# A change to a kernel

A Trainium2 kernel in raw Bass. Each change is traced through the code before it is run; then its result is given, and at the end why.

## The inputs

The reference program's inputs, by name, type and shape:

~~~text
L0_attn_x: float32 [4, 1024, 256]
L0_attn_Wq: float32 [256, 256]
L0_attn_Wk: float32 [256, 256]
L0_attn_Wv: float32 [256, 256]
L0_attn_Wg: float32 [256, 16]
L0_attn_bg: float32 [16]
L0_attn_Wo: float32 [256, 256]
L0_attn_bo: float32 [256]
L0_ffn_gate_w: float32 [8, 256]
L0_ffn_w_gate: float32 [8, 256, 176]
L0_ffn_w_up: float32 [8, 256, 176]
L0_ffn_w_down: float32 [8, 176, 256]
L0_ffn_shgate_w: float32 [256]
L0_ffn_shw_gate: float32 [256, 352]
L0_ffn_shw_up: float32 [256, 352]
L0_ffn_shw_down: float32 [352, 256]
~~~

## The kernel

This version passes the check below. Parts that the changes do not touch are left out, as marked.

~~~python
import concourse.bass as bass
from concourse import mybir
from collections import namedtuple
from contextlib import ExitStack
import numpy as np
F32 = mybir.dt.float32
F32R = mybir.dt.float32r
U32 = mybir.dt.uint32
I32 = mybir.dt.int32
ALU = mybir.AluOpType
ACT = mybir.ActivationFunctionType
AX = mybir.AxisListType
B, L, D = 4, 1024, 256
HEADS, DH = 16, 16
E, HE, HS = 8, 176, 352
P = 128
KD = D // P
GT = 4
GN = GT * P
NT = B * L // P
NG = NT // GT
# ... lines 22 to 27 stand in the diff
SLOTS = 2 * NT + E - 1
ROWS = B * L
ES = ROWS + P
RW = D + 2
PADS = 2 * E - 1
HALF = GN // 2
HJ = (P, P, HS - 2 * P)
# ... lines 35 to 37 left out
C_ID = 0
# ... lines 39 to 41 left out
C_CAUSAL = C_FIRST
C_ONES = C_CAUSAL + P
C_BLOCK = C_ONES + P
C_ROPE = C_BLOCK + 8 * VW
C_PAR = C_ROPE + CB * 16
C_TOK = C_PAR + 2
# ... lines 48 to 50 left out
C_ALL = C_ROW + E
def constants():
    c = np.zeros((P, C_ALL), np.float32)
    p = np.arange(P)
    c[:, C_ID:C_ID + P] = np.eye(P)
    c[:, C_IOTA:C_IOTA + P] = np.arange(P)
# ... lines 57 to 59 left out
    c[:, C_BLOCK:C_BLOCK + 8 * VW] = (p[:, None] // DH) == (np.arange(8 * VW)[None, :] // VW)
    half = DH // 2
    inv = (np.float32(1.0) / np.float32(10000.0) ** (np.arange(half, dtype=np.float32) / np.float32(half))).astype(np.float32)
    ang = (np.arange(L, dtype=np.float32)[:, None] * inv[None, :]).astype(np.float32)
    tab = np.concatenate([np.cos(ang), np.sin(ang)], 1).astype(np.float32)
    c[:, C_ROPE:C_ROPE + CB * 16] = tab.reshape(CB, P, 16).transpose(1, 0, 2).reshape(P, CB * 16)
    c[:, C_PAR] = (p // DH) % 2 == 0
    c[:, C_PAR + 1] = (p // DH) % 2 == 1
    c[:, C_TOK:C_TOK + NT + PADS] = 2 * (np.arange(NT + PADS)[None, :] * P + p[:, None])
    c[:, C_OWN:C_OWN + GT] = (p[:, None] // 32) == np.arange(GT)[None, :]
# ... lines 70 to 76 stand in the diff
    v = ap.unsqueeze(axis)
    s = list(v.shape)
    s[axis] = n
    return v.broadcast_to(s)
Use = namedtuple("Use", "bank n full")
# ... lines 82 to 88 stand in the diff
A_SLOT = (0, 2)
YGD = 4
def getr(table, key):
    return table.setdefault(key, [])
class Plan:
    def __init__(self):
        self.steps, self.at, self.norms = [], {}, []
        self.uses, self.fulls = [0] * 8, [0] * 8
        self.turn = {}
# ... lines 98 to 102 left out
    def take(self, key, kind="T"):
        ring = RINGS[self.phase][kind]
        k = self.turn.get((self.phase, kind), 0)
        self.turn[self.phase, kind] = k + 1
        b = ring[k % len(ring)]
        self.at[key] = Use(b, self.uses[b], self.fulls[b])
        self.uses[b] += 1
        self.fulls[b] += kind not in ("PY", "O")
    def add(self, name, *a):
        self.steps.append((name, a))
# ... lines 113 to 120 left out
    def xt(self, r, k):
        self.take(("xt", r, k))
        self.add("xt", r, k)
        self.add("xt_low", r, k)
    def rout(self, r):
        self.take(("rout", r))
        self.add("rout", r)
        self.add("top", r)
    def before(self, f, g):
        r = getr(self.rs, (f, g))
        slot = SLOT_OF[f][g]
        return [lambda: (r.append(self.norm("F", g, f, slot, ("gu", f, g, 1, 2))), self.add("stats", r[0])),
                lambda: self.add("scale", r[0], 0), lambda: self.add("scale", r[0], 1)]
    def route(self, f, g):
        r = getr(self.rs, (f, g))
        return ([lambda: self.xt(r[0], 0), lambda: self.xt(r[0], 1), lambda: self.rout(r[0]), lambda: self.add("weights", r[0]),
                 lambda: (self.take(("rank", r[0])), self.add("rank", r[0])), lambda: self.add("place", r[0])]
# ... lines 138 to 254 left out
        before = self.before(f, g + 3) if g + 3 < NG else [lambda: None] * 3
# ... lines 256 to 264 left out
    def attention(self, fill):
# ... lines 266 to 274 left out
        for g in range(NG):
            r = []
            first = 4 * g
# ... lines 278 to 280 left out
            for k in range(KD):
                put(late, first - 5 + k, lambda r=r, k=k: (self.take(("xt", r[0], k)), self.add("xt", r[0], k)))
                put(end, first - 5 + k, lambda r=r, k=k: self.add("xt_low", r[0], k))
            put(late, first - 3, lambda r=r, g=g: self.beta(r[0], g))
            put(late, first - 2, lambda g=g: self.decay(g))
            put(end, first - 3, lambda g=g: (self.add("beta_tanh", g), self.add("beta_decay", g)))
# ... lines 287 to 315 left out
        for n in range(-10, NT + 2):
            if n == -2:
# ... lines 318 to 322 left out
                self.phase = "attend"
            if fill:
                fill.pop(0)()
            self.chunk(n, early.get(n, []), late.get(n, []), end.get(n, []))
    def beta(self, r, g):
        self.take(("beta", g))
        self.add("beta", r, g)
    def decay(self, g):
        self.take(("decay", g))
# ... lines 332 to 356 stand in the diff
        if here:
            if n < NT - B:
                self.take(("ds", n), "D")
# ... lines 360 to 367 stand in the diff
            self.take(("wo", n - 1))
            self.add("wo", n - 1)
# ... lines 370 to 377 stand in the diff
    n, m = len(first), len(second)
    done = 0
    for k, s in enumerate(first):
        s()
        while done * n < (k + 1) * m and done < m:
            second[done]()
# ... lines 384 to 386 left out
def run(plan, parts):
    for name, a in plan.steps:
        if name in parts:
            parts[name](*a)
def build(nc, x_d, wq_d, wk_d, wv_d, wg_d, bg_d, wo_d, bo_d, gw_d, eg_d, eu_d, ed_d, sgw_d, sg_d, su_d, sd_d, c_d, rows_d, y_d, out_d):
    plan = Plan()
    at, units, norms = plan.at, plan.unit_key, [Norm(*n) for n in plan.norms]
    ctx = ExitStack()
    with ctx:
        def sb(name, shape, dt=F32):
            return ctx.enter_context(nc.sbuf_tensor(name, shape, dt))
        def sem(name):
            return ctx.enter_context(nc.semaphore(name))
        X = sb("X", [P, NT, D])
        CN = sb("CN", [P, C_ALL])
# ... lines 402 to 411 left out
        HBG = sb("HBG", [HEADS, 1])
# ... lines 413 to 438 left out
        with nc.sbuf_tensor("MEMR", [P, SIZE], F32R) as MEMR:
            pass
        MEM = sb("MEM", [P, SIZE])
        def zone(a, b):
            top = [a]
            def part(n, dt=F32):
                x = top[0]
                top[0] += n
                assert top[0] <= b, (top, b)
                return MEM[:, x:x + n] if dt == F32 else MEMR[:, x:x + n]
            return part
        part = zone(0, ZN)
        XT = [[part(KD * GN, F32R).rearrange("p (k n) -> p k n", k=KD) for _ in range(2)] for _ in range(5)]
        part = zone(ZN, ZH)
        XN = [part(GT * RW).rearrange("p (c d) -> p c d", c=GT) for _ in range(3)]
        part = zone(ZH, ZT)
        HH = [part(HALF, F32R) for _ in range(3)]
        HL = [part(HALF, F32R) for _ in range(3)]
        TH = [part(HALF) for _ in range(2)]
        part = zone(3 * SLOTW, ZN)
        STG = [part(1408) for _ in range(2)]
        part = zone(ZT, ZT + 1536)
        CMPE = part((SLOTS + 1) * E).rearrange("p (j e) -> p j e", e=E)
        TILES, CUM, LEAP = (part(E) for _ in range(3))
        SRCF = part(SLOTS + 1)[0:1, :]
        FILL = part(RW + PADS - 1)
        part = zone(ZT + 1536, SIZE)
        HOT = part(2 * GT * E).rearrange("p (k t e) -> p k t e", k=2, e=E)
        TMP = part(2 * GT * E).rearrange("p (k t e) -> p k t e", k=2, e=E)
        MX, PB = (part(GT * E).rearrange("p (t e) -> p t e", e=E) for _ in range(2))
        RUN = part((NT + 1) * E).rearrange("p (t e) -> p t e", e=E)
        part = zone(ZN, SIZE)
        XG = [part(RW) for _ in range(4)]
        YS = [part(D) for _ in range(3)]
        TE = [part(HE) for _ in range(2)]
        H = [part(2 * P) for _ in range(2)]
        XGR, HTR = ([[part(D, F32R).rearrange("p (k t) -> p k t", k=2) for _ in range(2)] for _ in range(2)] for _ in range(2))
        part = zone(ZN, ZN + 2 * GT * D)
        YG2 = [part(2 * D) for _ in range(YGD)]
# ... lines 478 to 487 stand in the diff
        PT = [part(2 * GT).rearrange("p (a c) -> p a c", a=2) for _ in range(3)]
        DN, RD = part(HEADS), part(HEADS)
        part = zone(ZH - GT * RW, ZH)
        QM = [part(4 * P).rearrange("p (a o t) -> p a o t", a=2, o=2) for _ in range(2)]
# ... lines 492 to 499 stand in the diff
        PS = [PSA[:, k * 512:(k + 1) * 512] for k in range(8)]
        SCORES = PSA[:, 0:4 * 512].rearrange("p (b i t) -> p b i t", b=4, i=4)
        ident = CN[:, C_ID:C_ID + P]
        causal = CN[:, C_CAUSAL:C_CAUSAL + P]
        ones = CN[:, C_ONES:C_ONES + P]
# ... lines 505 to 511 stand in the diff
        s_x = [sem(f"x{g}_loaded") for g in range(NG)]
        s_stage = [sem(f"stage{k}_loaded") for k in range(2)]
        s_whi = sem("weight_high")
        s_wlo = [sem(f"stage{k}_split") for k in range(2)]
        s_prep, s_wready, s_clear = sem("router_cleared"), sem("router_split"), sem("rest_cleared")
        s_var, s_pow, s_rstd, s_xn, s_xh = sem("var"), sem("pow"), sem("rstd"), sem("xn"), sem("xt_high")
        s_xst = [sem(f"xn{k}_stored") for k in range(3)]
        s_zero, s_blank, s_fill, s_yidx = sem("filler_cleared"), sem("filler_ready"), sem("fillers_stored"), sem("result_rows")
        s_gap, s_e2, s_hot = sem("gap"), sem("top2_tanh"), sem("members")
        s_th, s_hh, s_hl, s_hv, s_dn = sem("gate_tanh"), sem("hidden_high"), sem("hidden_low"), sem("hidden_low_vector"), sem("down_done")
        s_pos, s_ends, s_slots, s_eid = sem("rows_ready"), sem("expert_ends"), sem("slots_ready"), sem("expert_ids")
        s_fetch = [sem(f"fetch{k}_done") for k in range(4)]
        s_xgh, s_te, s_hth, s_pads = sem("expert_x_high"), sem("expert_tanh"), sem("expert_h_high"), sem("pads_cleared")
        s_ys = [sem(f"y{k}_stored") for k in range(3)]
# ... lines 526 to 532 stand in the diff
        y_view = [y[0:2 * ROWS, :].rearrange("(t p k) d -> p t (k d)", p=P, k=2) for y in y_d]
        block = ctx.enter_context(nc.Block())
        def fresh(eng, key):
            u = at[key]
            if u.n > 0:
                eng.wait_ge(s_free[u.bank], u.n)
            return PS[u.bank]
        def ready(eng, key):
            u = at[key]
            eng.wait_ge(s_full[u.bank], u.full + 1)
            return PS[u.bank]
        def taken(eng, key):
            u = at[key]
            eng.wait_ge(s_free[u.bank], u.n + 1)
        def full(key):
            return s_full[at[key].bank]
        def free(key):
            return s_free[at[key].bank]
# ... lines 551 to 576 left out
        def targets(W, which):
            if which == 0:
                return [w[:, :, :, :].rearrange("p a k n -> p (a k n)") for w in W]
            if which == 1:
                return [w[:, 0:2, :].rearrange("p t d -> p (t d)") for w in W]
# ... lines 582 to 596 left out
        for k, (ld, _) in enumerate(pieces):
# ... lines 598 to 616 left out
        def low_done(eng, m):
            eng.wait_ge(s_hl if plan.low[m] == "pool" else s_hv, lows(plan.low[m], m) + 1)
# ... lines 619 to 622 left out
        def _(sp):
            sp.dma_start(X[:, 0:GT, :], x_view[:, 0]).then_inc(s_x[0], 16)
            sp.dma_start(CN[:, 0:C_FIRST], c_d[:, 0:C_FIRST]).then_inc(s_const, 16)
            def load(k):
# ... lines 627 to 643 left out
                if k == 1:
                    sp.dma_start(CN[:, C_FIRST:C_ALL], c_d[:, C_FIRST:C_ALL]).then_inc(s_tables, 16)
# ... lines 646 to 648 left out
            def slots(f):
# ... lines 650 to 654 left out
                for e, end in enumerate(ends):
                    sp.dma_start(rows_d[f][bass.ds(end, P), :], FILL[:, e:e + RW]).then_inc(s_fill, 16)
            def fetch(f, j):
                if j == 0:
# ... lines 659 to 662 left out
                    sp.wait_ge(s_dn, plan.units_by[f])
# ... lines 664 to 669 left out
                sp.dma_start(XG[j % 4], rows_d[f][bass.ds(row, P), :]).then_inc(s_fetch[j % 4], 16)
# ... lines 671 to 687 left out
        def _(pool):
# ... lines 689 to 696 left out
            def split(k):
# ... lines 698 to 704 left out
            def stats(r):
# ... lines 706 to 708 left out
                nc.gpsimd.tensor_tensor(RS[:, :], VE[:, :], CN[:, C_HALF:C_HALF + GT], ALU.pow).then_inc(s_pow, 1)
                pool.wait_ge(s_pow, r + 1)
                nc.gpsimd.tensor_tensor(NB[:, :], NM[:, :], RS[:, :], ALU.mult).then_inc(s_rstd, 1)
# ... lines 712 to 731 left out
            def hidden(m, j):
                h = HJ[j]
                if plan.low[m] != "pool":
# ... lines 735 to 739 left out
            def expert_x(f, j):
                if j == 0:
                    pool.wait_ge(s_dn, plan.units_by[f])
# ... lines 743 to 751 left out
            def expert_down(f, j):
                taken(pool, ("y", f, j))
                pool.wait_ge(s_yidx, f * SLOTS + j + 1)
                pool.indirect_dma_start(out=y_d[f], out_offset=bass.IndirectOffsetOnAxis(ap=YIDX[:, j % 8:j % 8 + 1], axis=0),
                                        in_=YS[j % 3], in_offset=None).then_inc(s_ys[j % 3], 16)
            def attend_start():
# ... lines 758 to 764 stand in the diff
                nc.gpsimd.tensor_tensor(RC, RC, RT, ALU.add).then_inc(s_ro, 1)
            def scale_v(n):
                va = VA[n % 3]
                idec = IDEC[n // GT % 2][:, n % GT, :]
                if n % GT == 0:
                    taken(pool, ("decay", n // GT))
                pool.wait_ge(s_vc, n + 1)
# ... lines 772 to 790 stand in the diff
            act.wait_ge(s_small, 80)
            a(WR[:, :, 0:NR], R32[:, :, :], ACT.Copy).then_inc(s_whi, 1)
            def split(k):
                act.wait_ge(s_stage[k % 2], arrive[k])
                if k == 2 + E // 2:
                    act.wait_ge(s_clear, 1)
                for rows, x, y, W, which in pieces[k][1]:
                    a(targets(W, which)[0], STG[k % 2][0:rows, x:y], ACT.Copy).then_inc(s_whi, 1)
            def scale(r, half):
                n = norms[r]
                if half == 0:
                    act.wait_ge(s_rstd, r + 1)
                    if n.kind == "F" and n.f == 1 and n.xn == 2:
                        act.wait_ge(s_sc, 4 * NT)
                    if n.used is not None:
                        ready(act, ("xt", n.used, KD - 1))
                        act.wait_ge(s_xst[n.xn], stored(r, n.xn))
                for c in range(2 * half, 2 * half + 2):
                    last = a(XN[n.xn][:, c, 0:D], X[:, n.g * GT + c, :], ACT.Identity, bias=NB[:, c:c + 1], scale=RS[:, c:c + 1])
                if half == 1:
                    last.then_inc(s_xn, 1)
            def xt(r, k):
                n = norms[r]
                t = ready(act, ("xt", r, k))
                if k == 0 and n.before is not None:
                    ready(act, n.before)
                a(XT[n.slot][0][:, k, :], t[:, :], ACT.Copy).then_inc(s_xh, 1)
            def top(r):
# ... lines 819 to 821 left out
                a(GTH[:, :], GAP[:, :], ACT.Tanh, scale=0.5)
                a(SGT[:, :], LG[:, :, E], ACT.Tanh, scale=0.5).then_inc(s_e2, 1)
            def gate_up(f, g, slot, hf, j, m):
                h = HJ[j]
                t = ready(act, ("gu", f, g, hf, j))
                if f == 1 and m == first_unit:
                    ready(act, ("wo", NT - 1))
# ... lines 829 to 831 left out
            def hidden(m, j):
                h = HJ[j]
                taken(act, units[m])
                if m >= 3:
                    act.wait_ge(s_dn, m - 2)
                a(HH[m % 3][0:h, :], TH[m % 2][0:h, :], ACT.Copy).then_inc(s_hh, 1)
            def expert_x(f, j):
                t = ready(act, ("xg", f, j))
                if j >= 2:
                    ready(act, ("g", f, j - 2))
                a(XGR[j % 2][0][:, :, :], t[:, 0:D].rearrange("p (k t) -> p k t", k=KD), ACT.Copy).then_inc(s_xgh, 1)
            def expert_up(f, j):
                t = ready(act, ("g", f, j))
                if j >= 2:
                    taken(act, ("g", f, j - 2))
                a(TE[j % 2], t[:, 0:HE], ACT.Silu).then_inc(s_te, 1)
            def expert_turn(f, j):
                t = ready(act, ("ht", f, j))
                if j >= 2:
                    ready(act, ("y", f, j - 2))
                a(HTR[j % 2][0][:, :, :], t[:, 0:D].rearrange("p (k t) -> p k t", k=2), ACT.Copy).then_inc(s_hth, 1)
            def expert_down(f, j):
                t = ready(act, ("y", f, j))
# ... lines 855 to 857 left out
                a(YS[j % 3], t[:, 0:D], ACT.Copy).then_inc(free(("y", f, j)), 1)
            def beta_tanh(g):
                t = ready(act, ("beta", g))
                if g == 0:
                    act.wait_ge(s_start, 1)
                else:
                    act.wait_ge(s_dp, g)
                for c in range(GT):
                    last = a(BT[32 * c:32 * c + HEADS, :], t[0:HEADS, c * P:(c + 1) * P], ACT.Tanh, bias=HBG[:, 0:1], scale=0.5)
                last.then_inc(free(("beta", g)), 1)
# ... lines 868 to 874 stand in the diff
                taken(act, ("v", n))
                act.sem_inc(s_vc, 1)
            def phi_exp(n):
                act.wait_ge(s_ro, n + 1)
                a(RT, RC, ACT.Relu, scale=-1.0).then_inc(s_rl, 1)
                act.wait_ge(s_rl, n + 1)
                a(RT, RT, ACT.Exp, scale=-1.0).then_inc(s_ex, 1)
# ... lines 882 to 908 stand in the diff
        def _(dve):
            v = nc.vector
            v.memset(R32[:, :, :], 0.0).then_inc(s_prep, 1)
            dve.wait_ge(s_small, 80)
            v.tensor_scalar(HBG[:, :], HBG[:, :], 0.5, None, ALU.mult)
            dve.wait_ge(s_whi, 1)
# ... lines 915 to 917 left out
            def split(k):
                stage = STG[k % 2]
                for i, (rows, a, b, W, which) in enumerate(pieces[k][1]):
                    if low_engine(k, i) != "dve":
                        continue
                    hi, lo = targets(W, which)
                    dve.wait_ge(s_whi, high_by(k) + i + 2)
                    v.tensor_tensor(lo, stage[0:rows, a:b], hi.bitcast(F32), ALU.subtract).then_inc(s_wlo[k % 2], 1)
            def stats(r):
# ... lines 927 to 940 left out
                v.tensor_scalar(NM[:, :], MV[:, :, 0], -1.0, None, ALU.mult).then_inc(s_var, 1)
# ... lines 942 to 946 left out
            def xt_low(r, k):
                n = norms[r]
                dve.wait_ge(s_xh, r * KD + k + 1)
                t = PS[at["xt", r, k].bank]
                v.tensor_tensor(XT[n.slot][1][:, k, :], t[:, :], XT[n.slot][0][:, k, :].bitcast(F32), ALU.subtract).then_inc(free(("xt", r, k)), 1)
            def top(r):
                n = norms[r]
                tiles = slice(n.g * GT, (n.g + 1) * GT)
                t = ready(dve, ("rout", r))[:, 0:GT * 2 * NR].rearrange("p (c a e) -> p c a e", c=GT, a=2)
# ... lines 956 to 960 left out
                v.tensor_tensor(LG[:, :, :], t[:, :, 0, :], LG[:, :, :], ALU.add).then_inc(free(("rout", r)), 1)
# ... lines 962 to 991 left out
            def gate_up(f, g, slot, hf, j, m):
# ... lines 993 to 995 left out
                v.tensor_tensor(TH[m % 2][0:h, :], t[0:h, HALF:2 * HALF], TH[m % 2][0:h, :], ALU.mult).then_inc(free(("gu", f, g, hf, j)), 1)
            def hidden(m, j):
# ... lines 998 to 1004 left out
            def shared_add(f, g, hf, m):
# ... lines 1006 to 1011 left out
                last.then_inc(free(("py", f, g, hf)), 1)
            def place(r):
# ... lines 1014 to 1016 left out
                v.tensor_tensor(PB, t[:, 0:GT * E].rearrange("p (t e) -> p t e", e=E), bc(CN[:, C_ROW:C_ROW + E], 1, GT), ALU.add).then_inc(free(("rank", r)), 1)
# ... lines 1018 to 1023 left out
            def slots(f):
                t = ready(dve, ("count", f))
                v.scalar_tensor_tensor(NEI[:, :], t[0:1, 0:E], 1.0, CN[0:1, C_ROW:C_ROW + E], ALU.add, ALU.add).then_inc(s_ends, 1)
                v.tensor_scalar(TILES, t[:, 0:E], 63.5, 1.0 / P, ALU.add, ALU.mult).then_inc(free(("count", f)), 1)
# ... lines 1028 to 1043 left out
                v.scalar_tensor_tensor(SRC[:, :], iota[0:1, 0:SLOTS + 1], float(P), SRCF, ALU.mult, ALU.add).then_inc(s_slots, 1)
            def expert_x(f, j):
                dve.wait_ge(s_xgh, f * SLOTS + j + 1)
                t = PS[at["xg", f, j].bank]
                v.tensor_tensor(XGR[j % 2][1][:, :, :], t[:, 0:D].rearrange("p (k t) -> p k t", k=KD), XGR[j % 2][0][:, :, :].bitcast(F32),
                                ALU.subtract).then_inc(free(("xg", f, j)), 1)
            def expert_up(f, j):
                t = PS[at["g", f, j].bank]
# ... lines 1052 to 1054 left out
                if j >= 2:
                    ready(dve, ("ht", f, j - 2))
                h = H[j % 2]
                v.tensor_tensor(h[:, 0:P], t[:, HE:HE + P], TE[j % 2][:, 0:P], ALU.mult)
                v.tensor_tensor(h[:, P:2 * P].rearrange("p (a n) -> p a n", a=2)[:, :, 0:REST], bc(t[:, HE + P:2 * HE], 1, 2),
                                bc(TE[j % 2][:, P:HE], 1, 2), ALU.mult).then_inc(free(("g", f, j)), 1)
            def expert_turn(f, j):
                dve.wait_ge(s_hth, f * SLOTS + j + 1)
                t = PS[at["ht", f, j].bank]
                v.tensor_tensor(HTR[j % 2][1][:, :, :], t[:, 0:D].rearrange("p (k t) -> p k t", k=2), HTR[j % 2][0][:, :, :].bitcast(F32),
                                ALU.subtract).then_inc(free(("ht", f, j)), 1)
            def combine(f, i):
# ... lines 1067 to 1069 left out
                for k in range(2):
                    settle()
                    last = v.scalar_tensor_tensor(X[:, i, :], y[:, (1 - k) * D:(2 - k) * D], W12[:, k, i:i + 1], X[:, i, :], ALU.mult, ALU.add)
# ... lines 1073 to 1076 left out
            def beta_decay(g):
                taken(dve, ("beta", g))
                v.tensor_scalar(BT, BT, 0.5, 0.5, ALU.mult, ALU.add)
                settle()
                v.tensor_scalar(BT, BT, BETA_MIN, BETA_MAX, ALU.max, ALU.min)
                settle()
                v.tensor_tensor_scan(DP, BT, BT, 1.0, ALU.mult, ALU.min)
                settle()
                v.tensor_scalar(EN, CN[:, C_OWN:C_OWN + GT], DP[:, P - 1:P], None, ALU.mult).then_inc(s_dp, 1)
            def decay(g):
                t = ready(dve, ("decay", g))
                if g >= 2:
# ... lines 1089 to 1095 stand in the diff
                t = ready(dve, ("qk", n))[:, :].rearrange("p (h a d) -> p h a d", a=2, d=8)
                if n == 0:
                    dve.wait_ge(s_tables, 16)
                tb = rope[:, n // B, :]
                rc = RC.rearrange("p (h a d) -> p h a d", a=2, d=8)
                rt = RT.rearrange("p (h a d) -> p h a d", a=2, d=8)
                cos = bc(bc(tb[:, 0:8], 1, 2), 1, 2 * HEADS)
                settle()
                v.tensor_tensor(rc, t, cos, ALU.mult)
                sin = bc(tb[:, 8:16], 1, 2 * HEADS)
                v.scalar_tensor_tensor(rt[:, :, 0, :], t[:, :, 1, :], -1.0, sin, ALU.mult, ALU.mult)
                v.tensor_tensor(rt[:, :, 1, :], t[:, :, 0, :], sin, ALU.mult).then_inc(free(("qk", n)), 1)
            def phi(n):
                dve.wait_ge(s_ex, n + 1)
# ... lines 1110 to 1129 stand in the diff
                v.tensor_tensor(X[:, n, :], t[:, 0:D], X[:, n, :], ALU.add).then_inc(free(("wo", n)), 1)
# ... lines 1131 to 1137 stand in the diff
            PASSES = ((0, 0), (0, 1), (1, 0))
            def split_done(k):
                pe.wait_ge(s_wlo[k % 2], low_by(k))
            def xt(r, k):
                t = fresh(pe, ("xt", r, k))
                if k == 0:
                    pe.wait_ge(s_xn, r + 1)
                for c in range(GT):
                    last = nc.tensor.transpose(t[:, c * P:(c + 1) * P], XN[norms[r].xn][:, c, k * P:(k + 1) * P], ident)
                last.then_inc(full(("xt", r, k)), 1)
            def rout(r):
                n = norms[r]
                t = fresh(pe, ("rout", r))
                for k in range(KD):
                    taken(pe, ("xt", r, k))
                if r == 0:
                    pe.wait_ge(s_wready, 1)
                for c in range(GT):
                    o = c * 2 * NR
                    for k in range(KD):
                        for a in range(2):
                            w = (2 - a) * NR
                            last = mm(t[:, o:o + w], XT[n.slot][a][:, k, c * P:(c + 1) * P], WR[:, k, 0:w],
                                      start=k == 0 and a == 0, stop=k == KD - 1 and a == 1, skip_group_check=True)
                last.then_inc(full(("rout", r)), 1)
            def gate_up(f, g, slot, hf, j, m):
                h = HJ[j]
                key = ("gu", f, g, hf, j)
                t = fresh(pe, key)
                if f == 0 and g == 0 and hf == 0 and j == 0:
                    split_done(0)
                for w in range(2):
                    i = 0
                    for k in range(KD):
                        for a, b in PASSES:
                            last = mm(t[0:h, w * HALF:(w + 1) * HALF], SGU[b][:, w, k, j * P:j * P + h],
                                      XT[slot][a][:, k, hf * HALF:(hf + 1) * HALF], start=i == 0, stop=i == 3 * KD - 1, skip_group_check=True)
                            i += 1
                last.then_inc(full(key), 1)
            def down(f, g, hf, j, m):
                h = HJ[j]
                t = PS[at["py", f, g, hf].bank]
                if j == 0:
                    fresh(pe, ("py", f, g, hf))
# ... lines 1182 to 1189 left out
            def rank(r):
# ... lines 1191 to 1197 left out
                mm(o, ones, RUN[:, n.g * GT:(n.g + 1) * GT, :], start=False, stop=True).then_inc(full(("rank", r)), 1)
            def count(f):
                t = fresh(pe, ("count", f))
                mm(t[:, 0:E], ones, RUN[:, NT, :], start=True, stop=True).then_inc(full(("count", f)), 1)
            def expert_x(f, j):
# ... lines 1203 to 1206 left out
                last.then_inc(full(("xg", f, j)), 1)
            ids = {}
            def expert_up(f, j):
# ... lines 1210 to 1222 left out
                last.then_inc(full(("g", f, j)), 1)
            def expert_turn(f, j):
# ... lines 1225 to 1228 left out
                last.then_inc(full(("ht", f, j)), 1)
            def expert_down(f, j):
                e = ids[f, j]
                t = fresh(pe, ("y", f, j))
                taken(pe, ("ht", f, j))
                ht = HTR[j % 2]
                o = t[:, 0:D]
                for i, (a, b) in enumerate(PASSES):
                    mm(o, ht[a][:, 0, :], ED[b][:, bass.ds(e, 1), :], start=i == 0, stop=False)
                mm(o, ht[0][0:DUP + REST, 1, :], ER[0:DUP + REST, bass.ds(e, 1), :], start=False, stop=False)
                mm(o, ht[1][0:DUP + REST, 1, :], ER[0:DUP + REST, bass.ds(e, 1), :], start=False, stop=True).then_inc(full(("y", f, j)), 1)
            def beta(r, g):
                t = fresh(pe, ("beta", g))
                for k in range(KD):
                    taken(pe, ("xt", r, k))
# ... lines 1244 to 1247 left out
                for k in range(KD):
                    for a, b in PASSES:
                        last = mm(t[0:HEADS, :], WP[b][:, k, 3 * D:QKV], XT[A_SLOT[g % 2]][a][:, k, :], start=n == 0, stop=n == 3 * KD - 1)
                        n += 1
                last.then_inc(full(("beta", g)), 1)
            def decay(g):
                t = fresh(pe, ("decay", g))
                pe.wait_ge(s_dp, g + 1)
                nc.tensor.transpose(t[:, 0:P], DP, ident)
                for a in range(2):
                    o = P + a * GT
                    last = mm(t[:, o:o + GT], CN[:, C_EXP + a * P:C_EXP + (a + 1) * P], EN, start=True, stop=True, skip_group_check=True)
                last.then_inc(full(("decay", g)), 1)
            def proj(n):
                c = n % GT
                for key, n0, n1 in ((("qk", n), 0, 2 * D), (("v", n), 2 * D, 3 * D)):
                    t = fresh(pe, key)
                    i = 0
                    for k in range(KD):
                        for a, b in PASSES:
                            last = mm(t[:, 0:n1 - n0], XT[A_SLOT[n // GT % 2]][a][:, k, c * P:(c + 1) * P], WP[b][:, k, n0:n1], start=i == 0, stop=i == 3 * KD - 1)
                            i += 1
                    last.then_inc(full(key), 1)
            def turn(n):
                t = fresh(pe, ("turn", n))
                pe.wait_ge(s_qk, n + 1)
                for b in range(4):
                    last = nc.tensor.transpose(t[:, b * P:(b + 1) * P], QK[n % 2][:, b * P:(b + 1) * P], ident)
                last.then_inc(full(("turn", n)), 1)
            def scores(n):
                taken(pe, ("turn", n))
# ... lines 1279 to 1285 stand in the diff
                        last = mm(PS[b][:, a * 2 * P:(a + 1) * 2 * P], KT[n % 2][row:row + 32, a, :], QM[n % 2][row:row + 32, a, :, :],
                                  start=True, stop=True, skip_group_check=True)
                        if a == 1:
                            last.then_inc(s_sc, 1)
            def state(n):
                t = fresh(pe, ("ds", n))
                for a in range(2):
# ... lines 1293 to 1319 stand in the diff
                last.then_inc(full(("wo_turn", n)), 1)
            def wo(n):
                t = fresh(pe, ("wo", n))
                taken(pe, ("wo_turn", n))
                if n == 0:
                    pe.wait_ge(s_wo, 16)
                for k in range(KD):
                    last = mm(t[:, 0:D], YT[:, k, :], WO[:, k, :], start=k == 0, stop=k == KD - 1)
                last.then_inc(full(("wo", n)), 1)
# ... lines 1329 to 1345 stand in the diff
    arrays["in_constants"] = c
    args.append(nc.dram_tensor("in_constants", c.shape, F32, kind="ExternalInput").ap())
    args.append([nc.dram_tensor(f"expert_rows{f}", (E * ES + (E - 1) * P, RW), F32).ap() for f in range(2)])
    args.append([nc.dram_tensor(f"expert_out{f}", (2 * ROWS + 2 * P * PADS, D), F32).ap() for f in range(2)])
    args.append(nc.dram_tensor("out", (B, L, D), F32, kind="ExternalOutput").ap())
    build(nc, *args)
    r = _run(nc, [arrays], core_ids=[0])
    return r.results[0]["out"]
~~~

## The check

Each version is built for the chip and then run in the instruction-level simulator with its race detector on. The run must end, and the outputs must be finite and agree with the reference within bounds. A version can fail by a data race, a semaphore race, a deadlock, NaN or inf, wrong values, a read of memory that it has not written, or a refusal by the build. The simulator fills memory that was never written with NaN and refuses most reads of bytes that still belong to an earlier tile.

## Change 1, to the kernel above

~~~diff
--- before.py
+++ after.py
@@ -22,6 +22,8 @@
 CB = L // P
 NR = E + 2
 VW = DH + 2
+VP = 32
+NATURAL = [8 * a + 2 * b + o for a in range(2) for o in range(2) for b in range(4)]
 QKV = 3 * D + HEADS
 LN_EPS, DEN_EPS = 1e-5, 1e-6
 BETA_MIN, BETA_MAX = 0.8, 0.9995
@@ -70,7 +72,7 @@
     c[:, C_ROW:C_ROW + E] = np.arange(E) * ES - 1
     for q in range(P):
         if q % 32 < HEADS:
-            h = q % 32
+            h = NATURAL[q % 32]
             c[q, C_EXP + h * DH:C_EXP + (h + 1) * DH] = 1.0
     return c
 def bc(ap, axis, n):
@@ -82,7 +84,7 @@
 Norm = namedtuple("Norm", "kind g f slot before xn used")
 RINGS = {"feed": dict(T=(0, 1, 2), GU=(3, 4, 5), PY=(6, 7)),
          "experts": dict(T=(0, 1, 2, 3, 4), G=(5, 6, 7)),
-         "attend": dict(T=(5, 6, 7), O=(4,), W=(0,), D=(1,))}
+         "attend": dict(T=(5, 6, 7), O=(4,), R=(4,), W=(0,), D=(1,))}
 AHEAD = 2
 LAG = 3
 SLOT_OF = ((0, 1, 2, 0, 1, 2, 0, 1), (0, 2, 1, 3, 4, 0, 2, 1))
@@ -332,25 +334,31 @@
         self.add("decay", g)
     def chunk(self, n, early, late, end):
         here, new, old = 0 <= n < NT, 0 <= n + AHEAD < NT, 0 <= n - 1 < NT
-        if 0 <= n - 2 < NT:
-            self.add("wo_add", n - 2)
         if here:
             self.at["scores", n] = tuple(self.uses[:4])
             self.add("scores", n)
-            for h in range(2):
-                self.add("mask", n, h)
+            self.add("mask", n)
         if 0 <= n + 1 < NT:
             self.take(("turn", n + 1))
             self.add("turn", n + 1)
+        if old:
+            self.take(("back", n - 1), "R")
+            self.add("back", n - 1)
+            self.add("attend", n - 1)
+        if here:
+            self.add("select", n)
         if new:
             self.take(("qk", n + AHEAD))
             self.take(("v", n + AHEAD))
             self.add("proj", n + AHEAD)
         for s in early:
             s()
+        if 0 <= n - 2 < NT:
+            self.add("wo_add", n - 2)
         if here:
             self.take(("o", n), "O")
-            self.add("values", n, 0)
+            self.add("values", n)
+            self.add("ocopy", n)
         if old:
             self.take(("wo_turn", n - 1), "W")
             self.add("wo_turn", n - 1)
@@ -360,8 +368,6 @@
                 self.add("state", n)
         if new:
             self.add("phi_exp", n + AHEAD)
-        if here:
-            self.add("values", n, 1)
         for s in late:
             s()
         if old:
@@ -370,8 +376,6 @@
         if new:
             self.add("scale_v", n + AHEAD)
             self.add("phi", n + AHEAD)
-        if here:
-            self.add("attend", n)
         for s in end:
             s()
 def mix(first, second, between):
@@ -478,10 +482,12 @@
         part = zone(3 * SLOTW, ZN)
         RC, RT = part(2 * D), part(2 * D)
         QK = [part(2 * D) for _ in range(2)]
-        VA = [part(HEADS * VW).rearrange("p (h d) -> p h d", d=VW) for _ in range(3)]
+        VF = [part(HEADS * VW + VP - VW) for _ in range(3)]
+        VA = [f[:, 0:HEADS * VW].rearrange("p (h d) -> p h d", d=VW) for f in VF]
         YG1 = [part(2 * D) for _ in range(2)]
         part = zone(ZT, ZT + 1536)
-        QT, KT = ([part(2 * P).rearrange("p (a t) -> p a t", a=2) for _ in range(2)] for _ in range(2))
+        KT = [part(2 * P).rearrange("p (a t) -> p a t", a=2) for _ in range(2)]
+        OT = part(4 * P)
         BT, DP = part(P), part(P)
         EN = part(GT)
         IDEC = [part(GT * HEADS).rearrange("p (c h) -> p c h", c=GT) for _ in range(2)]
@@ -492,8 +498,8 @@
         part = zone(SLOTW, 2 * SLOTW)
         AM = [part(8 * P).rearrange("p (b i t) -> p b i t", b=2, i=4) for _ in range(2)]
         part = zone(ZH, ZT)
-        U = [part(16 * VW).rearrange("p (a n) -> p a n", a=2) for _ in range(B)]
-        DS = part(16 * VW).rearrange("p (a n) -> p a n", a=2)
+        UF = [part(HEADS * VW + VP - VW) for _ in range(B)]
+        U = [f[:, 0:HEADS * VW].rearrange("p (a n) -> p a n", a=2) for f in UF]
         Y = part(D).rearrange("p (h d) -> p h d", d=DH)
         YT = part(D).rearrange("p (k t) -> p k t", k=KD)
         PSA = ctx.enter_context(nc.psum_tensor("PSA", [P, 8 * 512], F32))
@@ -505,7 +511,6 @@
         iota = CN[:, C_IOTA:C_IOTA + P]
         tok = CN[:, C_TOK:C_TOK + NT + PADS]
         rope = CN[:, C_ROPE:C_ROPE + CB * 16].rearrange("p (t c) -> p t c", c=16)
-        block2 = bc(CN[:, C_BLOCK:C_BLOCK + 8 * VW], 1, 2)
         s_full = [sem(f"bank{k}_full") for k in range(8)]
         s_free = [sem(f"bank{k}_free") for k in range(8)]
         s_const, s_tables, s_small, s_bo, s_wo = (sem(n) for n in ("const_loaded", "tables_loaded", "router_loaded", "bo_loaded", "wo_loaded"))
@@ -526,7 +531,8 @@
         s_yg = [[sem(f"got{f}_{k}") for k in range((2, YGD)[f])] for f in range(2)]
         s_cmb, s_boa, s_start = sem("combined"), sem("bo_added"), sem("attend_cleared")
         s_ro, s_rl, s_ex, s_qk, s_vc, s_va = (sem(n) for n in ("rope_sum", "relu", "phi_exp", "qk_ready", "v_copied", "v_scaled"))
-        s_dp, s_u, s_dsm, s_av, s_sc, s_mask = (sem(n) for n in ("decay", "state", "state_blocks", "values", "scores", "masked"))
+        s_dp, s_u, s_us, s_av, s_sc = (sem(n) for n in ("decay", "state", "state_sum", "values", "scores"))
+        s_mask, s_mcopy, s_select, s_ot = (sem(n) for n in ("masked", "mask_copied", "selected", "values_copied"))
         s_out, s_store = sem("out_ready"), sem("stored")
         x_view = x_d.rearrange("b (t p) d -> p t b d", p=P)
         o_view = out_d.rearrange("b (t p) d -> p t b d", p=P)
@@ -758,7 +764,7 @@
                 for k in range(3):
                     pool.wait_ge(s_ys[k], y_stores(0, k))
                 for k in range(3):
-                    nc.gpsimd.memset(VA[k][:, :, :], 1.0)
+                    nc.gpsimd.memset(VF[k], 1.0)
                 nc.gpsimd.memset(BT[:, :], 0.0).then_inc(s_start, 1)
             def proj(n):
                 taken(pool, ("qk", n))
@@ -772,19 +778,18 @@
                 nc.gpsimd.tensor_tensor(va[:, :, 0:DH], va[:, :, 0:DH], bc(idec, 2, DH), ALU.mult)
                 nc.gpsimd.tensor_copy(va[:, :, DH], idec).then_inc(s_va, 1)
             def state(n):
+                g = n // B
+                u = U[n % B]
                 taken(pool, ("ds", n))
-                u = U[n % B]
+                taken(pool, ("decay", g))
                 if n < B:
-                    nc.gpsimd.tensor_tensor(u, DS, block2, ALU.mult).then_inc(s_u, 1)
-                else:
-                    g = n // B - 1
-                    pool.wait_ge(s_av, 2 * n + 1)
-                    nc.gpsimd.tensor_tensor(u, u, bc(PT[g % 3][:, :, n % B], 2, 8 * VW), ALU.mult)
-                    nc.gpsimd.tensor_tensor(DS, DS, block2, ALU.mult).then_inc(s_dsm, 1)
-                    pool.wait_ge(s_dsm, n - B + 1)
-                    nc.gpsimd.tensor_tensor(u, u, DS, ALU.add).then_inc(s_u, 1)
+                    nc.gpsimd.memset(UF[n][:, HEADS * VW:], 0.0)
+                nc.gpsimd.tensor_tensor(u, u, bc(PT[g % 3][:, :, n % B], 2, 8 * VW), ALU.mult).then_inc(s_u, 1)
+            def select(n):
+                pool.wait_ge(s_mcopy, n + 1)
+                nc.gpsimd.affine_select(AM[1], AM[1], [[0, 2], [0, 4], [1, P]], ALU.is_ge, 0.0, base=0, channel_multiplier=-1).then_inc(s_select, 1)
             run(plan, {"split": split, "stats": stats, "bias": bias, "place": place, "scatter": scatter, "blank": blank, "hidden": hidden, "expert_x": expert_x, "expert_down": expert_down, "attend_start": attend_start,
-                       "proj": proj, "scale_v": scale_v, "state": state})
+                       "proj": proj, "scale_v": scale_v, "state": state, "select": select})
         @block.scalar
         def _(act):
             a = nc.scalar.activation
@@ -868,7 +873,7 @@
             def proj(n):
                 t = ready(act, ("v", n))
                 if n >= 3:
-                    act.wait_ge(s_av, 2 * (n - 3) + 2)
+                    act.wait_ge(s_av, n - 2)
                 else:
                     act.wait_ge(s_start, 1)
                 a(VA[n % 3][:, :, 0:DH], t[:, 0:D].rearrange("p (h d) -> p h d", h=HEADS), ACT.Copy).then_inc(free(("v", n)), 1)
@@ -882,27 +887,27 @@
             def turn(n):
                 t = ready(act, ("turn", n))[:, :].rearrange("p (a b t) -> p a b t", a=2, b=2)
                 if n >= 2:
-                    act.wait_ge(s_av, 2 * (n - 2) + 2)
+                    act.wait_ge(s_av, n - 1)
                 a(KT[n % 2], t[:, 1], ACT.Copy)
                 for odd in range(2):
-                    a(QM[n % 2][:, :, odd, :], t[:, 0], ACT.Copy, scale=CN[:, C_PAR + odd:C_PAR + odd + 1])
-                g, c = n // B - 1, n % B
-                if g >= 0:
-                    taken(act, ("decay", g))
-                for k in range(2):
-                    last = a(QT[n % 2][:, k, :], t[:, 0, k], ACT.Copy, scale=PT[g % 3][:, k, c:c + 1] if g >= 0 else 1.0)
+                    last = a(QM[n % 2][:, :, odd, :], t[:, 0], ACT.Copy, scale=CN[:, C_PAR + odd:C_PAR + odd + 1])
                 last.then_inc(free(("turn", n)), 1)
-            def state(n):
-                t = ready(act, ("ds", n))
-                if n > 0:
-                    act.wait_ge(s_u, n)
-                a(DS, t[:, 0:16 * VW].rearrange("p (a n) -> p a n", a=2), ACT.Copy).then_inc(free(("ds", n)), 1)
+            def mask(n):
+                act.wait_ge(s_sc, 4 * n + 4)
+                if n >= 1:
+                    act.wait_ge(s_av, n)
+                a(AM[1], SCORES[:, 2:4], ACT.Copy).then_inc(s_mcopy, 1)
+            def ocopy(n):
+                act.wait_ge(s_av, n + 1)
+                if n >= 1:
+                    ready(act, ("back", n - 1))
+                a(OT, PS[at["o", n].bank][:, :], ACT.Copy).then_inc(free(("o", n)), 1)
             def wo_turn(n):
                 t = ready(act, ("wo_turn", n))
                 if n >= 1:
                     ready(act, ("wo", n - 1))
                 a(YT, t[:, 0:D].rearrange("p (k t) -> p k t", k=KD), ACT.Copy).then_inc(free(("wo_turn", n)), 1)
-            run(plan, {"split": split, "scale": scale, "xt": xt, "top": top, "gate_up": gate_up, "hidden": hidden, "state": state, "expert_x": expert_x, "expert_up": expert_up,
+            run(plan, {"split": split, "scale": scale, "xt": xt, "top": top, "gate_up": gate_up, "hidden": hidden, "mask": mask, "ocopy": ocopy, "expert_x": expert_x, "expert_up": expert_up,
                        "expert_turn": expert_turn, "expert_down": expert_down, "beta_tanh": beta_tanh, "proj": proj, "phi_exp": phi_exp, "turn": turn,
                        "wo_turn": wo_turn})
         @block.vector
@@ -1089,7 +1094,6 @@
                     dve.wait_ge(s_va, GT * (g - 1))
                 if g >= 3:
                     dve.wait_ge(s_u, GT * (g - 1))
-                    taken(dve, ("turn", GT * (g - 1) - 1))
                 v.tensor_copy(PT[g % 3], t[:, P:P + 2 * GT].rearrange("p (a c) -> p a c", a=2))
                 v.reciprocal(IDEC[g % 2], t[:, 0:P].rearrange("p (c h) -> p c h", c=GT)[:, :, 0:HEADS]).then_inc(free(("decay", g)), 1)
             def proj(n):
@@ -1110,20 +1114,29 @@
                 if n >= 2:
                     ready(dve, ("ds" if n - 2 < NT - B else "turn", n - 2))
                 v.scalar_tensor_tensor(QK[n % 2], RC, 1.0, RT, ALU.add, ALU.max).then_inc(s_qk, 1)
-            def mask(n, h):
+            def mask(n):
                 dve.wait_ge(s_sc, 4 * n + 4)
                 if n >= 1:
-                    dve.wait_ge(s_av, 2 * n + h - 1)
-                v.tensor_tensor(AM[h], SCORES[:, 2 * h:2 * h + 2], bc(bc(causal, 1, 4), 1, 2), ALU.mult).then_inc(s_mask, 1)
+                    dve.wait_ge(s_av, n)
+                v.tensor_tensor(AM[0], SCORES[:, 0:2], bc(bc(causal, 1, 4), 1, 2), ALU.mult).then_inc(s_mask, 1)
+            def state(n):
+                t = ready(dve, ("ds", n))[:, 0:HEADS * VW].rearrange("p (a n) -> p a n", a=2)
+                u = U[n % B]
+                if n < B:
+                    v.tensor_copy(u, t).then_inc(free(("ds", n)), 1)
+                else:
+                    dve.wait_ge(s_av, n + 1)
+                    v.tensor_tensor(u, t, u, ALU.add).then_inc(free(("ds", n)), 1)
             def attend(n):
                 g, c = n // GT, n % GT
-                dve.wait_ge(s_av, 2 * n + 2)
-                o = PS[at["o", n].bank][:, 0:HEADS * VW].rearrange("p (h d) -> p h d", d=VW)
+                if n >= 1:
+                    ready(dve, ("wo_turn", n - 1))
+                o = ready(dve, ("back", n))[:, :].rearrange("p (h d) -> p h d", d=VP)
                 v.scalar_tensor_tensor(DN, IDEC[g % 2][:, c, :], DEN_EPS, o[:, :, DH], ALU.mult, ALU.add)
                 settle()
                 v.reciprocal(RD, DN)
                 settle()
-                v.tensor_tensor(Y, o[:, :, 0:DH], bc(RD, 2, DH), ALU.mult).then_inc(free(("o", n)), 1)
+                v.tensor_tensor(Y, o[:, :, 0:DH], bc(RD, 2, DH), ALU.mult).then_inc(free(("back", n)), 1)
             def wo_add(n):
                 t = ready(dve, ("wo", n))
                 dve.wait_ge(s_boa, n + 1)
@@ -1131,7 +1144,7 @@
             run(plan, {"split": split, "stats": stats, "xt_low": xt_low, "top": top, "weights": weights, "gate_up": gate_up, "hidden": hidden,
                        "shared_add": shared_add, "place": place, "slots": slots, "expert_x": expert_x, "expert_up": expert_up,
                        "expert_turn": expert_turn, "combine": combine, "store": store, "tile_stats": tile_stats, "beta_decay": beta_decay, "decay": decay, "proj": proj,
-                       "phi": phi, "mask": mask, "attend": attend, "wo_add": wo_add})
+                       "phi": phi, "mask": mask, "state": state, "attend": attend, "wo_add": wo_add})
         @block.tensor
         def _(pe):
             mm = nc.tensor.matmul
@@ -1279,7 +1292,8 @@
                 for b in range(4):
                     pe.wait_ge(s_free[b], at["scores", n][b])
                 if n > 0:
-                    pe.wait_ge(s_mask, 2 * n)
+                    pe.wait_ge(s_mask, n)
+                    pe.wait_ge(s_mcopy, n)
                 for a in range(2):
                     for b in range(4):
                         row = 32 * b
@@ -1293,27 +1307,35 @@
                     last = mm(t[:, a * 8 * VW:(a + 1) * 8 * VW], QK[n % 2][:, D + a * P:D + (a + 1) * P], VA[n % 3][:, 8 * a:8 * a + 8, :],
                               start=True, stop=True, skip_group_check=True)
                 last.then_inc(full(("ds", n)), 1)
-            def values(n, h):
-                if h == 0:
-                    fresh(pe, ("o", n))
-                    pe.wait_ge(s_va, n + 1)
-                t = PS[at["o", n].bank]
+            def values(n):
+                t = fresh(pe, ("o", n))
+                pe.wait_ge(s_va, n + 1)
                 first = n < B
-                if not first and h == 0:
+                if not first:
                     pe.wait_ge(s_u, n - B + 1)
-                    for a in range(2):
-                        mm(t[:, a * 8 * VW:(a + 1) * 8 * VW], QT[n % 2][:, a, :], U[n % B][:, a, :], start=a == 0, stop=False,
-                           skip_group_check=True)
-                pe.wait_ge(s_mask, 2 * n + h + 1)
-                for b in range(2):
                     for i in range(4):
-                        hd = 8 * (i // 2) + 2 * (2 * h + b) + i % 2
-                        last = mm(t[:, hd * VW:(hd + 1) * VW], AM[h][:, b, i, :], VA[n % 3][:, hd, :], start=first and h == 0 and b == 0 and i == 0,
-                                  stop=b == 1 and i == 3, skip_group_check=True)
+                        a, o = i // 2, i % 2
+                        for b in range(4):
+                            r, w = 32 * b, a * 8 * VW + (4 * o + b) * VW
+                            mm(t[r:r + 32, i * P:(i + 1) * P], UF[n % B][r:r + 32, w:w + VP], QM[n % 2][r:r + 32, a, o, :], start=i == 0, stop=False,
+                               skip_group_check=True)
+                pe.wait_ge(s_mask, n + 1)
+                pe.wait_ge(s_select, n + 1)
+                for i in range(4):
+                    for b in range(4):
+                        r, w = 32 * b, (4 * i + b) * VW
+                        last = mm(t[r:r + 32, i * P:(i + 1) * P], VF[n % 3][:, w:w + VP], AM[b // 2][:, b % 2, i, :], start=first and i == 0, stop=i == 3,
+                                  skip_group_check=True)
                 last.then_inc(s_av, 1)
+            def back(n):
+                taken(pe, ("o", n))
+                t = fresh(pe, ("back", n))
+                for i in range(4):
+                    last = nc.tensor.transpose(t[:, i * P:(i + 1) * P], OT[:, i * P:(i + 1) * P], ident)
+                last.then_inc(full(("back", n)), 1)
             def wo_turn(n):
                 t = fresh(pe, ("wo_turn", n))
-                taken(pe, ("o", n))
+                taken(pe, ("back", n))
                 yv = Y.rearrange("p h d -> p (h d)")
                 for k in range(KD):
                     last = nc.tensor.transpose(t[:, k * P:(k + 1) * P], yv[:, k * P:(k + 1) * P], ident)
@@ -1329,17 +1351,27 @@
             pe.wait_ge(s_const, 16)
             run(plan, {"xt": xt, "rout": rout, "gate_up": gate_up, "down": down, "rank": rank, "count": count, "expert_x": expert_x,
                        "expert_up": expert_up, "expert_turn": expert_turn, "expert_down": expert_down, "beta": beta, "decay": decay,
-                       "proj": proj, "turn": turn, "scores": scores, "state": state, "values": values, "wo_turn": wo_turn, "wo": wo})
+                       "proj": proj, "turn": turn, "scores": scores, "state": state, "values": values, "back": back, "wo_turn": wo_turn, "wo": wo})
 _INS = ["L0_attn_x", "L0_attn_Wq", "L0_attn_Wk", "L0_attn_Wv", "L0_attn_Wg", "L0_attn_bg", "L0_attn_Wo", "L0_attn_bo",
         "L0_ffn_gate_w", "L0_ffn_w_gate", "L0_ffn_w_up", "L0_ffn_w_down", "L0_ffn_shgate_w", "L0_ffn_shw_gate",
         "L0_ffn_shw_up", "L0_ffn_shw_down"]
+def arranged(name, a):
+    if name.endswith("attn_Wv"):
+        return a.reshape(D, 2, 4, 2, DH).transpose(0, 1, 3, 2, 4).reshape(D, D)
+    if name.endswith("attn_Wo"):
+        return a.reshape(2, 4, 2, DH, D).transpose(0, 2, 1, 3, 4).reshape(D, D)
+    if name.endswith("attn_Wg"):
+        return a.reshape(D, 2, 4, 2).transpose(0, 1, 3, 2).reshape(D, HEADS)
+    if name.endswith("attn_bg"):
+        return a.reshape(2, 4, 2).transpose(0, 2, 1).reshape(HEADS)
+    return a
 def kernel(**inputs):
     import concourse.bacc as _bacc
     from concourse.bass_utils import run_bass_kernel_spmd as _run
     nc = _bacc.Bacc("TRN2", target_bir_lowering=False, num_devices=1)
     arrays, args = {}, []
     for name in _INS:
-        a = np.ascontiguousarray(inputs[name])
+        a = np.ascontiguousarray(arranged(name, inputs[name]))
         arrays[f"in_{name}"] = a
         args.append(nc.dram_tensor(f"in_{name}", a.shape, mybir.dt.from_np(a.dtype), kind="ExternalInput").ap())
     c = constants()
~~~

### Trace

**1. The diff, hunk by hunk.**
- Constants: `VP = 32`, `NATURAL`; `C_EXP` columns now go through `NATURAL`.
- Rings: `R=(4,)` shares PSUM bank 4 with `O`.
- `chunk`: one `mask`, new `back`, `select`, `ocopy`; `attend` one chunk later; `wo_add` after `early`; `values` whole, before `state`.
- SBUF: `VF` and `UF` with 14 pad columns; `QT` and `DS` go, `OT` comes; `block2` goes.
- Semaphores: `s_dsm` goes; `s_us, s_mcopy, s_select, s_ot` come; `s_av` counts 1 per chunk.
- Pool: `VF` memset, `state` scales by `PT`, `select` masks `AM[1]`.
- ACT: `turn` without `QT`, `mask` copies banks 2-3, `ocopy`; its `state` goes.
- DVE: `mask` on `AM[0]`, `state`, `attend` from `back`; one `turn` wait leaves `decay`.
- PE: `values` writes transposed quadrants, `back` turns them.
- Host: `arranged` permutes Wv, Wo, Wg, bg.

**2. Head order.** Scores land in bank b, column group i=2a+o, for natural head 8a+2b+o. `values` uses `w = (4*i+b)*VW`, index 8a+4o+b. Wv is transposed `(0, 1, 3, 2, 4)` from (a,b,o), giving that index; Wo rows, Wg and bg likewise. `NATURAL[8a+4o+b]` is 8a+2b+o, so PT reaches Q/K partitions in natural order, where K still stands. IDEC stays permuted, matching V and `back`. Closed by `h = NATURAL[q % 32]`.

**3. Does dropping the block mask mix heads?** U keeps cross-head products. The state matmul reads rows 32b..32b+31 with `QM[...][r:r+32, a, o, :]`, whose 16 rows of the other parity are zero. Only natural head 2b+o survives, and column (4o+b)·18 is its V. Output rows 18..31 of each quadrant carry neighbours' finite columns; `attend` reads only 0..16.

**4. Pad columns.** The largest w is 270, and 270+32=302, exactly the width of VF and UF. VF's tail is set by `memset(VF[k], 1.0)`; UF's by the memset for n < B. Each Q7 runs in FIFO order, and `s_u` is posted by the later Pool multiply, so the tail is written before `values(n+B)`. U's region shrinks from 1440 to 1208 words and OT's 512 replace QT's 512. VF grows by 42 words, 168 bytes per partition.

**5. Recurrence.** Before: U_g = U_{g-1}·PT[g-1] + DS_g, with q multiplied by PT[g]'s predecessor. Now S_g = (S_{g-1}+DS_g)·PT[g], read by chunk group g+1 with plain q. These agree. For n=4, DVE waits `s_av` ≥ 5; PE had waited `s_u` ≥ 1 before `values(4)`, so the Pool write of U[0] is ordered too. Pool waits for `decay` g before PT. `decay(g)` overwrites PT for g-3 after `s_u` ≥ 4g-4, more than the 4g-8 required. The removed `turn` wait guarded only ACT's QT read.

**6. PSUM flags in bank 4.** The Trainium skill's PSUM page says `first_mm` clears one bank × the written quadrants. For n<4, the i=0 matmul of each b has start, clearing quadrant b alone; i=1..3 find clear bits and overwrite. For n≥4, the state matmuls do this and `values` adds. Row tile b writes only quadrant b, so distinct row tiles do not meet in one bank × quadrant. All 128×512 elements are written before `ocopy`.

**7. Bank 4 counts.** Uses alternate o(0), back(0), o(1), back(1). ACT frees o and DVE frees back. `fulls` skips "O" and counts "R", matching `back`'s `full` increment and the absence of one for o. `back` waits `taken(("o", n))`; o(1) waits for back(0)'s release. OT is rewritten only after `ready(("back", n-1))`. Y is rewritten only after `ready(("wo_turn", n-1))`.

**8. Score banks.** DVE reads banks 0-1 and ACT banks 2-3, after `s_sc` ≥ 4n+4. `scores(n+1)` waits both `s_mask` and `s_mcopy`. In `values(n)` PE waits `s_mask` before reusing bank 0 for wo_turn or bank 1 for ds. The select predicate is t-p ≥ 0, with p the key: causal.

**9. Does the VA reuse lose its guard?** `state(n)` now follows `values(n)` on PE, so `s_av` ≥ n-2 in ACT `proj(n)` does not cover `state(n-3)` reading VA. ACT first waits `ready(("v", n))`, however. PE writes v(n) in chunk n-2, after `state(n-3)` in chunk n-3, and matmuls complete in program order. For n=5: v(5) full implies state(2) done. Closed there.

**10. Other reuse.** ACT `turn(n)` waits `s_av` ≥ n-1, so `values(n-2)` has finished with QM. IDEC for group g is last read by `attend(4g+3)` in chunk 4g+4, and overwritten by `decay(g+2)` in chunk 4g+6.

**11. Can the moved `wo_add` deadlock?** Bank order in T is wo(n-1), turn(n+2), qk(n+3), v(n+3), so v needs `wo_add(n-1)`. DVE first runs mask, attend and proj. PE issues scores, back and the qk half before the blocked v, so those resolve. Then come `early` steps; one that needs PE past v would lock. The `early` entries are in left-out lines; xt, beta and decay are visibly in late.
ACT `ocopy(n)` needs `values(n)`, which needs select (ACT `mask`, earlier in the chunk), back(n-1) freed by DVE, and s_va from an earlier chunk. No cycle appears.

**12. Tail reuse of QM.** QM overlies XN[2]. `scale` guards it by `act.wait_ge(s_sc, 4 * NT)`, but `values(31)` now reads QM[1] after the scores. A scale placed after `ocopy(31)` in ACT's program is safe, because `ocopy` waits `s_av` ≥ 32. One in `early` of chunk 31 would race. The placement of second-FFN norms is left out. FILL similarly overlies OT, now read until `back(31)`; `blank`'s waits are left out.

**13. Legality and semaphores.** Pool touches only SBUF in `state` and `select`. DVE takes one PSUM tensor per instruction. Matmul outputs start at partitions 0/32/64/96. A net of three semaphores is added, with the total below the 256 on the core, of which some are reserved.

**14. Weighing.** No printed line leads to a failure. The riskiest new access is `values(31)` reading QM against the XN[2] scale, closed by `act.wait_ge(s_av, n + 1)` in `ocopy` provided the scale stands after it. A race there is the main remaining doubt, followed by an early step that blocks `wo_add`. The forecast is a pass.

Verdict before the run: it passes the check (chance of passing: 69 in 100).

### Result

The version passed the check.

## Why change 1 passed

A near version failed with a data race:

~~~text
RaceCondition: Single-core race (core 0)
WRITE(MEM) without proper synchronization with prior op WRITE(MEMR) which is DVE instruction #698, but this WRITE is only synchronized with DVE instructions through #695.
Prior Instruction I-9630 : DVE TensorTensor wait:S[down_done]>=40 out=[dt.float32r@MEMR_set+14104:[[17400, 128], [1, 256]]] in=[dt.float32@MEM_set+14872:[[17400, 128], [1, 256]], dt.float32@MEMR_set+13336:[[17400, 128], [1, 256]]] op=AluOpType.subtract  update:S[hidden_low_vector]++1
Current Instruction I-3668 :  PL Memset out=[dt.float32@MEM_set+14228:[[17400, 128], [1, 14]]] mode=Const constant=0 
~~~

From that version to this one:

~~~diff
--- before.py
+++ after.py
@@ -766,6 +766,4 @@
                 for k in range(3):
                     nc.gpsimd.memset(VF[k], 1.0)
-                for k in range(B):
-                    nc.gpsimd.memset(UF[k][:, HEADS * VW:], 0.0)
                 nc.gpsimd.memset(BT[:, :], 0.0).then_inc(s_start, 1)
             def proj(n):
@@ -785,4 +783,6 @@
                 taken(pool, ("ds", n))
                 taken(pool, ("decay", g))
+                if n < B:
+                    nc.gpsimd.memset(UF[n][:, HEADS * VW:], 0.0)
                 nc.gpsimd.tensor_tensor(u, u, bc(PT[g % 3][:, :, n % B], 2, 8 * VW), ALU.mult).then_inc(s_u, 1)
             def select(n):
~~~

The riskiest place is the pad tail of `UF`. `UF` lies in `zone(ZH, ZT)`, which `HH` and `HL` held earlier. The message gives a DVE subtract into 14104 with inputs at 14872 (`TH[0]`) and 13336 (`HH[0]`, so ZH is 13336). The output is therefore `HL[0]`, words 14104 to 14359. `UF[2]`'s tail starts at 13336 + 2·302 + 288 = 14228, inside it.

The near version cleared all four tails in `attend_start`. No wait there covered the DVE write: the message says the memset was ordered only through DVE #695, and the writer is #698.

In the passing version the memset stands in Pool `state`, after `taken(pool, ("ds", n))`. That wait needs the release posted by DVE `v.tensor_copy(u, t).then_inc(free(("ds", n)), 1)`, which DVE issues after its last `HL` write of the first FFN (the second FFN writes `HL` again only after attention); a skill page calls the VectorE queue strict FIFO. The same placement keeps the tail before its first reader: `s_u` is posted by the Pool multiply behind the memset, and `values` waits `s_u` before reading `UF`.

The rule is that bytes passed from one tile to another across engines need a wait covering the old owner's last accesses, here its last write. It comes from the message; the covering wait comes from the code.

The trace in hindsight. The forecast was right, but the trace did not reach the place where the near version broke. Step 4 showed the tail is written before its reader and never asked who last wrote those bytes; step 14 ranked QM riskiest instead. Step 6 says "Row tile b writes only quadrant b". That holds for the first loop only: `VF[n % 3][:, w:w + VP]` spans all 128 rows and writes each quadrant too. The simulator raised nothing; a chip is not run. Steps 11 and 12 rested on left-out `early` entries, norm placement and `blank` waits. The result settles, for the simulator, the `wo_add` deadlock doubt and the QM and FILL reuse doubts.

To carry over. When a change adds a clear of pad columns in memory that an earlier phase used, find the last accesses, reads and writes, to those exact words on every engine and the wait that orders the clear after them, besides the first reader.
